# A change to a kernel

A Trainium2 kernel in Tile for eight cores. Each change is traced through the code before it is run; then its result is given, and at the end why.

## The inputs

From the reference program:

~~~python
kernel_name = 'mk_xattn_ffn_d1_seqx_r4_3fc444'
~~~

The reference program's inputs, by name, type and shape, before any split over the cores:

~~~text
x: bfloat16 [128, 128, 256]
ctx_1024: bfloat16 [128, 128, 256]
L0_xattn_Wq: bfloat16 [256, 256]
L0_xattn_Wk: bfloat16 [256, 256]
L0_xattn_Wv: bfloat16 [256, 256]
L0_xattn_lambda_q1: bfloat16 [8]
L0_xattn_lambda_q2: bfloat16 [8]
L0_xattn_lambda_k1: bfloat16 [8]
L0_xattn_lambda_k2: bfloat16 [8]
L0_ffn_gate_w: bfloat16 [16, 256]
L0_ffn_w_gate: bfloat16 [16, 256, 128]
L0_ffn_w_up: bfloat16 [16, 256, 128]
L0_ffn_w_down: bfloat16 [16, 128, 256]
L0_ffn_ws_gate: bfloat16 [256, 128]
L0_ffn_ws_up: bfloat16 [256, 128]
L0_ffn_ws_down: bfloat16 [128, 256]
~~~

## The kernel

This version passes the check below. Parts that the changes do not touch are left out, as marked.

~~~python
from collections import deque
import concourse.bass as bass
import concourse.tile as tile
from concourse import mybir
from concourse.replica_groups import CoreAddress, get_dma_mask_from_physical, logical_to_physical_core_id
BF = mybir.dt.bfloat16
F16 = mybir.dt.float16
F32 = mybir.dt.float32
U32 = mybir.dt.uint32
I32 = mybir.dt.int32
ACT = mybir.ActivationFunctionType
ALU = mybir.AluOpType
AX = mybir.AxisListType
P = 128
NB = 16
D = 256
NE = 16
GROUPS = [[2 * g, 2 * g + 1] for g in range(8)]
R_LO = 1e-30
CHUNKS = [list(range(0, 8)), list(range(8, 13)), list(range(13, 16))]
def input_shard_spec():
    s = ("core_a", "core_b", "hbm")
    return {"x": (s, None, None), "ctx_1024": (s, None, None)}
def to_rank0(arm):
    phys = logical_to_physical_core_id(arm.logical - arm.logical % 8, arm.pa.node_id)
    a = CoreAddress.from_physical(phys)
    return a.pnc, a.rid, get_dma_mask_from_physical(arm.pa.phys, phys)
def kernel(tc, ins, outs):
# ... lines 29 to 32 left out
    with ExitStack() as es:
        ET = mybir.EngineType
        es.enter_context(tc.manual_schedule(engines={ET.PE, ET.Activation, ET.DVE, ET.Pool}))
        cp = es.enter_context(tc.tile_pool(name="const", bufs=1))
        pp = es.enter_context(tc.tile_pool(name="persist", bufs=1))
        wk = es.enter_context(tc.tile_pool(name="work", bufs=2))
        es_att = ExitStack()
        dp = es.enter_context(tc.tile_pool(name="dram", bufs=1, space=bass.MemoryType.DRAM))
        ps_sc = es.enter_context(tc.tile_pool(name="ps_sc", bufs=3, space=bass.MemoryType.PSUM))
        ps_av = es.enter_context(tc.tile_pool(name="ps_av", bufs=2, space=bass.MemoryType.PSUM))
        ps_ms = es.enter_context(tc.tile_pool(name="ps_ms", bufs=3, space=bass.MemoryType.PSUM))
        ap_ = es_att.enter_context(tc.tile_pool(name="attn", bufs=1))
        wa = es_att.enter_context(tc.tile_pool(name="wattn", bufs=2))
        def ms(name, dt=F32, parts=P):
            return ps_ms.tile([parts, 512 if dt == F32 else 1024], dt, tag="ms", name=name)
        x_sb = pp.tile([P, NB, D], BF, name="x_sb")
        ctx_sb = ap_.tile([P, NB, D], BF, name="ctx_sb")
        wnat = {nm: ap_.tile([P, 2, D], BF, name="nat" + nm) for nm in ("Wq", "Wk", "Wv")}
        def ldx(gi, qx_, qc_):
            lo, hi = GROUPS[gi][0], GROUPS[gi][-1] + 1
            qx_.dma_start(x_sb[:, lo:hi, :], x_in[lo:hi].rearrange("b t d -> t b d"))
            qc_.dma_start(ctx_sb[:, lo:hi, :], ctx_in[lo:hi].rearrange("b t d -> t b d"))
        def ldw(nm, q):
            q.dma_start(wnat[nm][:], ins["L0_xattn_" + nm][:, :].rearrange("(c p) i -> p c i", p=P))
        ldx(0, nc.sync, nc.scalar)
        ldw("Wq", nc.sync)
        ldw("Wk", nc.scalar)
        ldw("Wv", nc.sync)
        lv = ap_.tile([P, 4, 8], BF, name="lv")
        for i, nm in enumerate(("lambda_q1", "lambda_k1", "lambda_q2", "lambda_k2")):
            nc.scalar.dma_start(lv[:, i, :], ins["L0_xattn_" + nm].rearrange("(o n) -> o n", o=1).to_broadcast([P, 8]))
        ldx(1, nc.sync, nc.sync)
        ldx(2, nc.sync, nc.sync)
        gnat = ap_.tile([NE, D], BF, name="gnat")
        nc.sync.dma_start(gnat[:], ins["L0_ffn_gate_w"][:, :])
        wgu = [cp.tile([P, NE + 1, 2, P], BF, name=f"wgu{z}") for z in range(2)]
        wd = cp.tile([P, NE + 1, D], BF, name="wd")
        ones = cp.tile([P, P], BF, name="ones")
        nc.vector.memset(ones[:], 1.0)
        onesh = cp.tile([P, P], F16, name="onesh")
        nc.vector.memset(onesh[:], 1.0)
        ident = cp.tile([P, P], BF, name="ident")
        nc.gpsimd.affine_select(ident[:], ones[:], pattern=[[1, P]], compare_op=ALU.is_equal, fill=0.0, base=0, channel_multiplier=-1)
        identh = cp.tile([P, P], F16, name="identh")
        nc.gpsimd.affine_select(identh[:], onesh[:], pattern=[[1, P]], compare_op=ALU.is_equal, fill=0.0, base=0, channel_multiplier=-1)
        mh = cp.tile([P, 4], F32, name="mh")
        nc.vector.memset(mh[:], -0.5)
        Va = ap_.tile([P, 8, NE, 17], BF, name="Va")
        nc.vector.memset(Va[:, :, :, 16:17], 1.0)
        Qx = [pp.tile([P, 8, 2, 256], BF, name=f"Qx{i}") for i in range(3)]
        nc.vector.memset(Qx[0][:], 0.0)
        nc.gpsimd.memset(Qx[1][:], 0.0)
        nc.vector.memset(Qx[2][:], 0.0)
        su = cp.tile([P, P], BF, name="su")
        lti = cp.tile([NE, NE], BF, name="lti")
        io = cp.tile([P, NE], F32, name="io")
        iot = cp.tile([NE, 40], F32, name="iot")
        zt = cp.tile([P, D], F16, name="zt")
        jm = cp.tile([P, 8], F32, name="jm")
        WT = {}
        def wtrans(nm):
            wt = cp.tile([P, 2, D], BF, name="T" + nm)
            pt = ms("ptw", BF)
            for kk in range(2):
                for c in range(2):
                    nc.tensor.transpose(pt[:, kk * D + c * P:kk * D + (c + 1) * P], wnat[nm][:, c, kk * P:(kk + 1) * P], ident[:])
            if nm == "Wv":
                nc.vector.tensor_copy(wt[:].rearrange("p k d -> p (k d)"), pt[:, 0:512])
            else:
                nc.scalar.copy(
                    wt[:].rearrange("p k (g i j) -> p (k g) i j", i=8, j=8),
                    pt[:, 0:512].rearrange("p (g j i) -> p g i j", i=8, j=8))
            WT[nm] = wt
        def late_setup():
            nc.vector.memset(zt[:], 0.0)
            nc.gpsimd.affine_select(su[:], ones[:], pattern=[[1, P]], compare_op=ALU.is_gt, fill=0.0, base=0, channel_multiplier=-1)
            yield
            nc.gpsimd.affine_select(lti[:], ones[0:NE, 0:NE], pattern=[[1, NE]], compare_op=ALU.is_ge, fill=0.0, base=0, channel_multiplier=-1)
            nc.gpsimd.iota(io[:], pattern=[[1, NE]], base=0, channel_multiplier=0, allow_small_or_imprecise_dtypes=True)
            nc.gpsimd.iota(iot[:], pattern=[[P, 40]], base=0, channel_multiplier=0, allow_small_or_imprecise_dtypes=True)
            nc.vector.reduce_sum(jm[:], ident[:].rearrange("p (a j) -> p j a", j=8), axis=AX.X)
            yield
        def late_loads():
            for gi in range(3, len(GROUPS)):
                ldx(gi, nc.sync, nc.sync)
                yield from rest(3)
            for h in range(2):
                for z, nm in ((0, "w_gate"), (1, "w_up")):
                    yield from rest(3)
                    nc.sync.dma_start(wgu[z][:, 8 * h:8 * h + 8, :, :].rearrange("p e c m -> p e (c m)"), ins["L0_ffn_" + nm][8 * h:8 * h + 8].rearrange("e (p c) m -> p e (c m)", c=2))
                yield from rest(3)
                nc.sync.dma_start(wd[:, 8 * h:8 * h + 8, :], ins["L0_ffn_w_down"][8 * h:8 * h + 8].rearrange("e m h -> m e h"))
            yield from rest(2)
            nc.sync.dma_start(wgu[0][:, NE, :, :].rearrange("p c m -> p (c m)"), ins["L0_ffn_ws_gate"][:, :].rearrange("(p c) m -> p (c m)", c=2))
            nc.sync.dma_start(wgu[1][:, NE, :, :].rearrange("p c m -> p (c m)"), ins["L0_ffn_ws_up"][:, :].rearrange("(p c) m -> p (c m)", c=2))
            nc.sync.dma_start(wd[:, NE, :], ins["L0_ffn_ws_down"][:, :])
            for c2 in range(2):
                for q in range(0, TMs[c2], 8):
                    yield from rest(3)
                    n = min(8, TMs[c2] - q)
                    nc.sync.dma_start(xsd[c2][P * q:P * (q + n), :].rearrange("(p s) d -> p s d", p=P), zt[:].unsqueeze(1).to_broadcast([P, n, D]))
        x1 = pp.tile([P, NB, D], F32, name="x1")
        xn2 = pp.tile([P, NB, D], F16, name="xn2")
        xn2T = pp.tile([P, 2, NB * P], F16, name="xn2T")
        ob = xn2[:].bitcast(BF)
        st1 = pp.tile([P, NB, 6], F32, name="st1")
        mv1 = pp.tile([P, NB, 2], F32, name="mv1")
        ve1 = pp.tile([P, NB], F32, name="ve1")
        nm1 = pp.tile([P, NB], F32, name="nm1")
        nm2 = pp.tile([P, NB], F32, name="nm2")
        rs1 = pp.tile([P, NB], F32, name="rs1")
        st2 = pp.tile([P, NB, 6], F32, name="st2")
        mv2 = pp.tile([P, NB, 2], F32, name="mv2")
        ve2 = pp.tile([P, NB], F32, name="ve2")
        rs2 = pp.tile([P, NB], F32, name="rs2")
        Rall = pp.tile([P, NB, 32], F32, name="Rall")
        lamn = cp.tile([P, 1], F32, name="lamn")
        gwT = cp.tile([P, 2, NE], BF, name="gwT")
        def small_setup():
            lp = ap_.tile([P, 2, 8], F32, name="lp")
            nc.vector.tensor_mul(lp[:, 0, :], lv[:, 0, :], lv[:, 1, :])
            nc.vector.tensor_mul(lp[:, 1, :], lv[:, 2, :], lv[:, 3, :])
            ls = ap_.tile([P, 2], F32, name="ls")
            nc.vector.reduce_sum(ls[:], lp[:], axis=AX.X)
            le = ap_.tile([P, 2], F32, name="le")
            nc.scalar.activation(le[:], ls[:], ACT.Exp)
            nc.vector.tensor_sub(lamn[:], le[:, 1:2], le[:, 0:1])
            nc.vector.tensor_scalar(lamn[:], lamn[:], -0.8, None, ALU.add)
            yield
            pt = ms("ptg", BF)
            for kk in range(2):
                nc.tensor.transpose(pt[:, kk * NE:(kk + 1) * NE], gnat[:].rearrange("p (d two) -> p two d", two=2)[:, kk, :], ident[0:NE, 0:NE])
            nc.vector.tensor_copy(gwT[:], pt[:, 0:2 * NE].rearrange("p (k e) -> p k e", k=2))
            yield
        G = {}
        live = [0]
        done = [-1]
        tail = [False]
        def acq(n=1):
            while live[0] + n > 3:
                yield
            live[0] += n
        def rel(n=1):
            live[0] -= n
        slots = {"t": 2, "c": 4}
        def take(k):
            while slots[k] == 0:
                yield
            slots[k] -= 1
        def rest(n):
            for _ in range(n):
                yield
        def prep(gi):
            grp = GROUPS[gi]
            n = len(grp)
            b0 = grp[0]
            gs = slice(b0, b0 + n)
            for b in grp:
                nc.vector.bn_stats(st1[:, b, :], x_sb[:, b, :])
                nc.vector.bn_aggr(mv1[:, b, :], st1[:, b, :])
                yield
            nc.vector.tensor_scalar(ve1[:, gs], mv1[:, gs, 1], 1e-5, None, ALU.add)
            nc.gpsimd.tensor_tensor(rs1[:, gs], ve1[:, gs], mh[:, 0:n], ALU.pow)
            yield
            xT = wa.tile([P, 2, n * P], F16, tag="xT", name="xT")
            cT = wa.tile([P, 2, n * P], BF, tag="cT", name="cT")
# ... lines 199 to 210 left out
            for b in grp:
                xn = wa.tile([P, D], F16, bufs=4, name="xn")
# ... lines 213 to 228 left out
            QT = wa.tile([P, 2, n * P], BF, tag="QT", name="QT")
            KT = wa.tile([P, 2, n * P], BF, bufs=3, tag="KT", name="KT")
# ... lines 231 to 257 left out
        def scores(b, c, rr):
            qx, KT, bi = G[b]
            if c == 0 and rr == 0:
                cur[b] = (wa.tile([P, 32, P], BF, name="E"), wa.tile([P, 32, 16], F32, name="A"))
            E = cur[b][0]
            scs = []
            for r in range(2):
                sc = ps_sc.tile([P, 512], F32, tag="sc", name="sc")
                scs.append((r, sc))
                lo = 64 * r
                nc.tensor.matmul(
                    sc[:].rearrange("p (j t) -> p j t", j=4),
                    KT[lo:lo + 64, c, bi * P:(bi + 1) * P],
                    qx[lo:lo + 64, 4 * rr:4 * rr + 4, c, bi * P:(bi + 1) * P],
                    start=True, stop=True)
            for r, sc in scs:
                s0 = c * 16 + r * 8 + rr * 4
                nc.scalar.activation(E[:, s0:s0 + 4, :], sc[:].rearrange("p (j t) -> p j t", t=P), ACT.Exp, scale=0.35355339059327373)
        avt = {}
        def avs(b, c, rr):
            E, A = cur[b]
            va = Va[:, b % 8]
            if rr == 0:
                avt[b, c] = ps_av.tile([P, 16, 17], F32, tag="av", name="av")
            av = avt[b, c]
            for s in [*range(4 * rr, 4 * rr + 4), *range(8 + 4 * rr, 12 + 4 * rr)]:
                nc.tensor.matmul(av[:, s, :], E[:, c * 16 + s, :], va[:, c * 8 + s // 2, :], start=True, stop=True)
        def norm(b, c):
            A = cur[b][1]
            av = avt.pop((b, c))
            cs = slice(c * 16, c * 16 + 16)
            nc.vector.reciprocal(Rall[:, b, cs], av[:, :, 16])
            nc.vector.tensor_tensor(A[:, cs, :], av[:, :, 0:16], Rall[:, b, cs].unsqueeze(2).to_broadcast([P, 16, 16]), ALU.mult)
        posted = [-1]
        def post(b):
            A = cur.pop(b)[1]
            Av = A[:].rearrange("p (h two) d -> p h two d", two=2)
            yield
            t1 = wa.tile([P, 16, 16], F32, name="t1")
            nc.vector.scalar_tensor_tensor(t1[:], Av[:, :, 1, :], lamn[:, 0:1], Av[:, :, 0, :], ALU.mult, ALU.add)
            yield
            (nc.vector if tail[0] else nc.gpsimd).tensor_tensor(x1[:, b, :], t1[:].rearrange("p h d -> p (h d)"), x_sb[:, b, :], ALU.add)
            yield
            yield
            nc.vector.bn_stats(st2[:, b, :], x1[:, b, :])
            nc.vector.bn_aggr(mv2[:, b, :], st2[:, b, :])
            nc.vector.tensor_scalar(ve2[:, b:b + 1], mv2[:, b, 1:2], 1e-5, None, ALU.add)
            yield
            nc.gpsimd.tensor_tensor(rs2[:, b:b + 1], ve2[:, b:b + 1], mh[:, 0:1], ALU.pow)
# ... lines 307 to 321 left out
        def slow_batch(i):
            one = lambda t: t[:, bass.ds(i, 1), :].rearrange("p a d -> p (a d)")
            sw = lambda shape, dt, name: wa.tile(shape, dt, bufs=1, name="slow_" + name)
# ... lines 325 to 345 left out
            A = wk.tile([P, 32, 16], F32, tag="sil", name="slow_A")
            for c in range(2):
                for r in range(4):
# ... lines 349 to 358 left out
                    df = wk.tile([P, 4, P], F32, tag="sila", bufs=1, name="slow_df")
# ... lines 360 to 393 left out
        def guard(ci):
# ... lines 395 to 398 left out
            R = Rall[:, b0:b0 + nb, :].rearrange("p b s -> p (b s)")
            gd = pp.tile([P, 4], F32, name=f"gd{ci}")
            okb = pp.tile([P, 1], BF, name=f"okb{ci}")
            nc.vector.tensor_reduce(gd[:, 0:1], R, axis=AX.X, op=ALU.min)
            nc.vector.tensor_reduce(gd[:, 1:2], R, axis=AX.X, op=ALU.max)
            nc.vector.tensor_scalar(gd[:, 2:3], gd[:, 0:1], R_LO, None, ALU.is_ge)
            nc.vector.tensor_scalar(gd[:, 3:4], gd[:, 1:2], 1e30, None, ALU.is_le)
            nc.vector.tensor_tensor(okb[:], gd[:, 2:3], gd[:, 3:4], ALU.mult)
            yield
            yield from acq()
            pf = ms("pf")
            nc.tensor.matmul(pf[0:1, 0:1], okb[:], ones[:, 0:1], start=True, stop=True)
            yield
            fl = pp.tile([1, 1], I32, name=f"fl{ci}")
            nc.vector.tensor_scalar(fl[:], pf[0:1, 0:1], 127.5, None, ALU.is_lt)
            rel()
            yield
            yield from acq(3)
            fv = nc.values_load(fl[0:1, 0:1], engines=[ET.PE, ET.Activation, ET.DVE, ET.Pool, ET.SP], min_val=0, max_val=1, skip_runtime_bounds_check_because="the result of a comparison is 0 or 1")
            with tc.If(fv > 0):
                with tc.For_i(b0, b0 + nb) as i:
                    slow_batch(i)
            rel(3)
            guarded.append(ci)
            yield
        guarded = []
        fin_b = set()
        def gate(ci):
            bs = CHUNKS[ci]
            nb = len(bs)
            L = pp.tile([P, nb, NE], F32, name=f"L{ci}")
            M8 = pp.tile([P, nb, 8], F32, name=f"M8{ci}")
            I8 = pp.tile([P, nb, 8], U32, name=f"I8{ci}")
            yield from guard(ci)
            yield from acq()
            pl = ms("pl")
            for i, b in enumerate(bs):
                for kk in range(2):
                    nc.tensor.matmul(pl[:, i * NE:(i + 1) * NE], xn2T[:, kk, b * P:(b + 1) * P], gwT[:, kk, :], start=(kk == 0), stop=(kk == 1))
            yield
            nc.vector.tensor_copy(L[:].rearrange("p b e -> p (b e)"), pl[:, 0:nb * NE])
            rel()
            for i in range(nb):
                nc.vector.max(M8[:, i, :], L[:, i, :])
                if i % 3 == 2:
                    yield
            for i in range(nb):
                nc.vector.max_index(I8[:, i, :], M8[:, i, :], L[:, i, :])
                if i % 3 == 2:
                    yield
            If = pp.tile([P, nb, 2], F32, name=f"If{ci}")
            nc.vector.tensor_copy(If[:], I8[:, :, 0:2])
            m1 = pp.tile([P, nb, NE], BF, name=f"m1{ci}")
            m2 = pp.tile([P, nb, NE], BF, name=f"m2{ci}")
            iob = io[:].unsqueeze(1).to_broadcast([P, nb, NE])
            for m, i in ((m1, 0), (m2, 1)):
                nc.vector.tensor_tensor(m[:], iob, If[:, :, i:i + 1].to_broadcast([P, nb, NE]), ALU.is_equal)
            G["m", ci] = (m1, m2)
            sg = pp.tile([P, nb, 2], F32, name=f"sg{ci}")
            G["w", ci] = sg
            G["M8", ci] = M8
            yield
        def weights(ci):
            sg, M8 = G["w", ci], G["M8", ci]
            nb = len(CHUNKS[ci])
            nc.vector.tensor_scalar(sg[:], M8[:, :, 0:2], -1.0, 80.0, ALU.mult, ALU.min)
            yield
            nc.scalar.activation(sg[:], sg[:], ACT.Exp)
            yield
            nc.vector.tensor_scalar(sg[:], sg[:], 1.0, None, ALU.add)
            nc.vector.reciprocal(sg[:], sg[:])
            sm = pp.tile([P, nb], F32, name=f"sm{ci}")
            nc.vector.tensor_tensor(sm[:], sg[:, :, 0], sg[:, :, 1], ALU.add)
            yield
            nc.vector.tensor_scalar(sm[:], sm[:], 1e-20, None, ALU.add)
            nc.vector.reciprocal(sm[:], sm[:])
            nc.vector.scalar_tensor_tensor(sg[:], sm[:].unsqueeze(2).to_broadcast([P, nb, 2]), 2.5, sg[:], ALU.mult, ALU.mult)
            yield
        def act_h(pg, pu, n, h):
            if tail[0]:
                s = wk.tile([P, 512], BF, tag="sil", name="sil")
                nc.scalar.activation(s[:, 0:n], pg, ACT.Silu)
                yield
                nc.vector.tensor_tensor(h, s[:, 0:n], pu, ALU.mult)
            else:
                s = wk.tile([P, 512], F32, tag="sil", name="th")
                nc.scalar.activation(s[:, 0:n], pg, ACT.Tanh, scale=0.5)
                yield
                a = wk.tile([P, 512], F32, tag="sila", bufs=1, name="sila")
                nc.vector.scalar_tensor_tensor(a[:, 0:n], s[:, 0:n], 1.0, pg, ALU.add, ALU.mult)
                nc.vector.scalar_tensor_tensor(h, a[:, 0:n], 0.5, pu, ALU.mult, ALU.mult)
        def shared(ci, hsh):
            bs = CHUNKS[ci]
            for i in range(0, len(bs), 4):
                n = min(4, len(bs) - i) * P
                t0 = bs[i] * P
                yield from acq(2)
                pg, pu = ms("pg"), ms("pu")
                for pz, z in ((pg, 0), (pu, 1)):
                    for kk in range(2):
                        nc.tensor.matmul(pz[:, 0:n], wgu[z][:, NE, kk, :], xn2T[:, kk, t0:t0 + n], start=(kk == 0), stop=(kk == 1))
                yield
                yield from act_h(pg[:, 0:n], pu[:, 0:n], n, hsh[:, i * P:i * P + n])
                rel(2)
                yield
        TMs = [2 * len(c) + 15 for c in CHUNKS[:2]]
        xsd, yd = [], []
        for ci in range(2):
            xsd.append(dp.tile([TMs[ci] * P, D], F16, name=f"xsd{ci}"))
            yd.append(dp.tile([TMs[ci] * P, D], BF, name=f"yd{ci}"))
        def par(gens, width):
            act = []
            gens = deque(gens)
            while gens or act:
                if gens and len(act) < width:
                    act.append(gens.popleft())
                for g in list(act):
                    if next(g, "end") == "end":
                        act.remove(g)
                yield
        def tiles(ci, t0, n, xs, et, yv):
            yield from take("t")
            yield from acq()
            pt = ms("pxs", F16)
            for i in range(n):
                for kk in range(2):
                    nc.tensor.transpose(pt[:, kk * 512 + i * P:kk * 512 + (i + 1) * P], xs[:, t0 % 8 + i, :].rearrange("p (d two) -> p two d", two=2)[:, kk, :], identh[:])
            yield
            xsT = wk.tile([P, 2, 512], F16, name="xsT")
            nc.vector.tensor_copy(xsT[:, :, 0:n * P], pt[:].rearrange("p (k t) -> p k t", k=2)[:, :, 0:n * P])
            rel()
            yield
            yield from acq(2)
            ev = []
            for i in range(n):
                ev.append(nc.values_load(et[0:1, t0 + i:t0 + i + 1], engines=[ET.PE], min_val=0, max_val=NE - 1, skip_runtime_bounds_check_because="clamped to 15 by the min above and a count of true comparisons is never negative"))
            pg, pu = ms("pg"), ms("pu")
            for pz, z in ((pg, 0), (pu, 1)):
                for i in range(n):
                    for kk in range(2):
                        nc.tensor.matmul(pz[:, i * P:(i + 1) * P], wgu[z][:, bass.ds(ev[i], 1), kk, :].rearrange("p a m -> p (a m)"), xsT[:, kk, i * P:(i + 1) * P], start=(kk == 0), stop=(kk == 1))
                yield
            h = wk.tile([P, 512], BF, name="h")
            yield from act_h(pg[:, 0:n * P], pu[:, 0:n * P], n * P, h[:, 0:n * P])
            rel(2)
            yield
            Y = wk.tile([P, 4, D], BF, name="Y")
            for i in range(0, n, 2):
                m = min(2, n - i)
                yield from acq()
                py = ms("py")
                for q in range(m):
                    nc.tensor.matmul(py[:, q * D:(q + 1) * D], h[:, (i + q) * P:(i + q + 1) * P], wd[:, bass.ds(ev[i + q], 1), :].rearrange("p a h -> p (a h)"), start=True, stop=True)
                yield
                nc.scalar.copy(Y[:, i:i + m, :], py[:, 0:m * D].rearrange("p (s d) -> p s d", d=D))
                rel()
            nc.sync.dma_start(yv[:, t0:t0 + n, :], Y[:, 0:n, :])
            slots["t"] += 1
            yield
        def comb(ci, i, b, slu, hsh):
            sg = G["w", ci]
            yield from take("c")
            Yg = wk.tile([P, 2, D], BF, bufs=4, name="Yg")
            dg = wk.tile([P, 2, P], BF, bufs=4, name="dg")
            for k in range(2):
                nc.gpsimd.indirect_dma_start(Yg[:, k, :], None, yd[ci][:], bass.IndirectOffsetOnAxis(slu[:, k, i:i + 1], 0))
                nc.vector.tensor_scalar(dg[:, k, :], ident[:], sg[:, i, k:k + 1], None, ALU.mult)
                yield
            yield from rest(3 if tail[0] else 6)
            yield from acq()
            po = ms("po")
            nc.tensor.matmul(po[:, 0:D], hsh[:, i * P:(i + 1) * P], wd[:, NE, :], start=True, stop=False)
            for k in range(2):
                nc.tensor.matmul(po[:, 0:D], dg[:, k, :], Yg[:, k, :], start=False, stop=(k == 1))
            yield
            nc.vector.tensor_tensor(ob[:, b, :], po[:, 0:D], x1[:, b, :], ALU.add)
            fin_b.add(b)
            slots["c"] += 1
            rel()
            yield
        def sparse(ci):
            bs = CHUNKS[ci]
            nb = len(bs)
            T = 2 * nb + 15
            yield from gate(ci)
            m1, m2 = G["m", ci]
            M = pp.tile([P, nb, NE], BF, name=f"M{ci}")
            nc.vector.tensor_tensor(M[:], m1[:], m2[:], ALU.add)
            yield
            yield from acq()
            pc = ms("pc", parts=NE)
            for i in range(nb):
                nc.tensor.matmul(pc[:, 0:P], M[:, i, :], ones[:], start=(i == 0), stop=(i == nb - 1))
            yield
            md = pp.tile([NE, P], I32, name=f"md{ci}")
            nc.vector.tensor_scalar(md[:], pc[:, 0:P], 127.0, None, ALU.add)
            rel()
            nc.vector.tensor_scalar(md[:], md[:], -128, None, ALU.bitwise_and)
            nt = pp.tile([NE, P], BF, name=f"nt{ci}")
            nc.vector.tensor_copy(nt[:], md[:])
            yield
            yield from acq(2)
            pr = ms("pr")
            nc.tensor.matmul(pr[:, 0:nb * NE], su[:], M[:].rearrange("p b e -> p (b e)"), start=True, stop=False)
            for i in range(nb - 1):
                nc.tensor.matmul(pr[:, (i + 1) * NE:nb * NE].rearrange("p (b e) -> p b e", e=NE), ones[:], M[:, i:i + 1, :].to_broadcast([P, nb - 1 - i, NE]), start=False, stop=False)
            nc.tensor.matmul(pr[:, 0:nb * NE].rearrange("p (b e) -> p b e", e=NE), nt[:], su[0:NE, 0:NE].unsqueeze(1).to_broadcast([NE, nb, NE]), start=False, stop=True)
            pcum = ms("pcum", parts=NE)
            nc.tensor.matmul(pcum[:, 0:T], lti[:], nt[:, 0:T], start=True, stop=True)
            yield
            prv = pr[:, 0:nb * NE].rearrange("p (b e) -> p b e", e=NE)
            sl = pp.tile([P, 2, nb], F32, name=f"sl{ci}")
            tmps = []
            for k, m in enumerate((m1, m2)):
                tmp = wk.tile([P, 8, NE], F32, name="tmp")
                nc.vector.tensor_tensor(tmp[:, 0:nb, :], m[:], prv, ALU.mult)
                tmps.append(tmp)
            cm = pp.tile([NE, T], BF, name=f"cm{ci}")
            nc.vector.tensor_tensor(cm[:], pcum[:, 0:T], iot[:, 0:T], ALU.is_le)
            rel(2)
            for k in range(2):
                nc.vector.reduce_sum(sl[:, k, :], tmps[k][:, 0:nb, :], axis=AX.X)
            slu = pp.tile([P, 2, nb], U32, name=f"slu{ci}")
            nc.vector.tensor_copy(slu[:], sl[:])
            yield
            yield from acq()
            pe = ms("pe")
            nc.tensor.matmul(pe[0:1, 0:T], ones[0:NE, 0:1], cm[:], start=True, stop=True)
            yield
            et = pp.tile([1, T], I32, name=f"et{ci}")
            nc.vector.tensor_scalar(et[:], pe[0:1, 0:T], 15.0, None, ALU.min)
            rel()
            hsh = pp.tile([P, nb * P], BF, name=f"hsh{ci}")
            def scat():
                sct = []
                for i, b in enumerate(bs):
                    for k in range(2):
                        ins_ = nc.gpsimd.indirect_dma_start(xsd[ci][:], bass.IndirectOffsetOnAxis(slu[:, k, i:i + 1], 0), xn2[:, b, :], None)
                        for o in sct:
                            tc.declare_no_dep(getattr(ins_, "ins", ins_), getattr(o, "ins", o), reason="every scatter of a chunk writes slots of its own")
                        sct.append(ins_)
                        yield
                        if not tail[0]:
                            yield
                yield from rest(3 if tail[0] else 6)
            def rest_of():
                yield from weights(ci)
                yield from shared(ci, hsh)
            yield from par([scat(), rest_of()], 2)
            xv = xsd[ci][0:T * P, :].rearrange("(s p) d -> p s d", p=P)
            xss = []
            for lo in range(0, T, 8):
                hi = min(T, lo + 8)
                xs = wk.tile([P, 8, D], F16, bufs=4, tag="xs", name="xs")
                nc.sync.dma_start(xs[:, 0:hi - lo, :], xv[:, lo:hi, :])
                xss.append(xs)
            yield from rest(3 if tail[0] else 6)
            yv = yd[ci][0:T * P, :].rearrange("(s p) d -> p s d", p=P)
            yield from par([tiles(ci, t0, min(4, T - t0), xss[t0 // 8], et, yv) for t0 in range(0, T, 4)], 2)
            yield from rest(3 if tail[0] else 6)
            yield from par([comb(ci, i, b, slu, hsh) for i, b in enumerate(bs)], 4)
        def dense(ci):
            bs = CHUNKS[ci]
            nb = len(bs)
            yield from gate(ci)
            yield from weights(ci)
            tail[0] = True
            m1, m2 = G["m", ci]
            sg = G["w", ci]
            route = pp.tile([P, nb, NE], BF, name="route")
            r2 = pp.tile([P, nb, NE], BF, name="r2")
            for m, k, d in ((m1, 0, route), (m2, 1, r2)):
                nc.vector.tensor_tensor(d[:], m[:], sg[:, :, k:k + 1].to_broadcast([P, nb, NE]), ALU.mult)
            nc.vector.tensor_tensor(route[:], route[:], r2[:], ALU.add)
            yield from acq()
            prt = ms("prt", BF, parts=NE)
            for i in range(nb):
                nc.tensor.transpose(prt[:, i * P:(i + 1) * P], route[:, i, :], ident[:])
            rT = pp.tile([NE, nb * P], BF, name="rT")
            nc.vector.tensor_copy(rT[:], prt[:, 0:nb * P])
            rel()
            rD = dp.tile([NE, nb * P], BF, name="rD")
            nc.sync.dma_start(rD[:], rT[:])
            N = nb * P
            rBs = [q[:].rearrange("p j c t -> p (j c t)")[:, 0:8 * N].rearrange("p (e t) -> p e t", e=8) for q in Qx[:2]]
            for hf in range(2):
                nc.sync.dma_start(rBs[hf], rD[8 * hf:8 * hf + 8, :].unsqueeze(0).to_broadcast([P, 8, N]))
            yield
            t0 = bs[0] * P
            pos = []
            def fin_down(e, h2):
                if e == NE:
                    for _ in range(2):
                        pos.append(ps_av.tile([P, 2, D], F32, tag="av", name="po"))
                for t in range(nb):
                    nc.tensor.matmul(pos[t // 2][:, t % 2, :], h2[:, t * P:(t + 1) * P], wd[:, e, :], start=(e == NE and t % 2 == 0), stop=(e == NE - 1 and (t % 2 == 1 or t == nb - 1)))
            pend = deque()
            for e in [NE, *range(NE)]:
                gu = [ps_sc.tile([P, 512], F32, tag="sc", name="gu") for _ in range(2)]
                for z in range(2):
                    for kk in range(2):
                        nc.tensor.matmul(gu[z][:, 0:N], wgu[z][:, e, kk, :], xn2T[:, kk, t0:t0 + N], start=(kk == 0), stop=(kk == 1))
                if len(pend) == 2:
                    fin_down(*pend.popleft())
                h2 = wk.tile([P, N], BF, bufs=3, name="h2")
                s = wk.tile([P, 512], BF, tag="sil", name="sil")
                nc.scalar.activation(s[:, 0:N], gu[0][:, 0:N], ACT.Silu)
                if e < NE:
                    nc.vector.tensor_tensor(h2[:], s[:, 0:N], gu[1][:, 0:N], ALU.mult)
                    nc.vector.tensor_tensor(h2[:], h2[:], rBs[e // 8][:, e % 8, :], ALU.mult)
                else:
                    nc.vector.tensor_tensor(h2[:], s[:, 0:N], gu[1][:, 0:N], ALU.mult)
                pend.append((e, h2))
                yield
            while pend:
                fin_down(*pend.popleft())
            for t, b in enumerate(bs):
                nc.vector.tensor_tensor(ob[:, b, :], pos[t // 2][:, t % 2, :], x1[:, b, :], ALU.add)
                fin_b.add(b)
        def run(g):
            for _ in g:
                pass
        posts, bg = [], []
        pgens = [prep(gi) for gi in range(1, len(GROUPS))]
        def rnd():
            for g in list(posts):
                if next(g, "end") == "end":
                    posts.remove(g)
            for g in pgens[:2]:
                if next(g, "end") == "end":
                    pgens.remove(g)
            for g in list(bg):
                if next(g, "end") == "end":
                    bg.remove(g)
        cur_g = [0]
        rn = [0]
        def dummy(n, src=None):
            for i in range(n):
                nc.tensor.matmul(warm[:, 0:P], ones[:], ones[:], start=True, stop=True)
# ... lines 738 to 743 left out
        for nm in ("Wq", "Wk", "Wv"):
# ... lines 745 to 753 left out
        for gi, grp in enumerate(GROUPS):
# ... lines 755 to 780 left out
        while 2 not in guarded:
            rnd()
        es_att.close()
        fin = es.enter_context(tc.tile_pool(name="fin", bufs=1))
# ... lines 785 to 787 left out
        evs = {b0: fin.tile([P, 8, nb, D], BF, name=f"ev{b0}")[:] for b0, nb in ((0, 8), (8, 5), (15, 1))}
        evs[13] = Qx[2][:].rearrange("p j c t -> p (j c t)").rearrange("p (r b d) -> p r b d", r=8, b=2)
        def send(k, cc):
            for arm in tc.SwitchCoreId([ET.Pool]):
                pid, rid, mask = to_rank0(arm)
                r = arm.logical % 8
                for b0, nb in pieces[k]:
                    cc.remote_dma(evs[b0][:, r].rearrange("p b d -> p (b d)"), ob[:, b0:b0 + nb, :].rearrange("p b d -> p (b d)"), remote_sem=cc.sems[k], pid=pid, routing_id=rid, dma_engine_mask=mask)
                if r == 0:
                    cc.wait_inc(cc.sems[k], len(pieces[k]) * (4 * 16 + 4 * 8), acquire=[evs[b0] for b0, _ in pieces[k]])
            with tc.If(pid0 < 1):
                for b0, nb in pieces[k]:
                    for i in range(nb):
                        nc.sync.dma_start(ov[:, :, b0 + i, :], evs[b0][:, :, i, :])
# ... lines 802 to 809 left out
~~~

## The check

Each version is built for the chip and then run in the instruction-level simulator with its race detector on. The run must end, and the outputs must be finite and agree with the reference within bounds. A version can fail by a data race, a semaphore race, a deadlock, NaN or inf, wrong values, a read of memory that it has not written, or a refusal by the build. The simulator fills memory that was never written with NaN and refuses most reads of bytes that still belong to an earlier tile. Tile gives a tile its slot at its first write; tiles of one tag take their slots in the order in which the code first writes them, while other ready work may be reordered; a deadlock over slots is found when the kernel is built. The race detector takes semaphore waits and drains, with what follows from them, as order. Queue order serves between TensorE's matmuls and transposes, except in the row-tile case below; on another engine it does not order a compute instruction's write after an earlier compute instruction's read, whatever the distance. It also counts as data races, when nothing orders them, two engines on one PSUM bank and 32-partition quadrant, reads included; two matmuls from different row tiles of one tiling mode into one bank and quadrant; and two Pool instructions in which different Q7 cores both read or both write the same 16 partitions, the cores being counted from each operand's start partition. A wait on an engine's compute instruction covers its earlier compute instructions. Most reads of SBUF or PSUM bytes last written under another tensor's name are refused, padding included.

## Change 1, to the kernel above

~~~diff
--- before.py
+++ after.py
@@ -38,9 +38,9 @@
         wk = es.enter_context(tc.tile_pool(name="work", bufs=2))
         es_att = ExitStack()
         dp = es.enter_context(tc.tile_pool(name="dram", bufs=1, space=bass.MemoryType.DRAM))
-        ps_sc = es.enter_context(tc.tile_pool(name="ps_sc", bufs=3, space=bass.MemoryType.PSUM))
+        ps_sc = es.enter_context(tc.tile_pool(name="ps_sc", bufs=4, space=bass.MemoryType.PSUM))
         ps_av = es.enter_context(tc.tile_pool(name="ps_av", bufs=2, space=bass.MemoryType.PSUM))
-        ps_ms = es.enter_context(tc.tile_pool(name="ps_ms", bufs=3, space=bass.MemoryType.PSUM))
+        ps_ms = es.enter_context(tc.tile_pool(name="ps_ms", bufs=2, space=bass.MemoryType.PSUM))
         ap_ = es_att.enter_context(tc.tile_pool(name="attn", bufs=1))
         wa = es_att.enter_context(tc.tile_pool(name="wattn", bufs=2))
         def ms(name, dt=F32, parts=P):
@@ -67,6 +67,7 @@
         nc.sync.dma_start(gnat[:], ins["L0_ffn_gate_w"][:, :])
         wgu = [cp.tile([P, NE + 1, 2, P], BF, name=f"wgu{z}") for z in range(2)]
         wd = cp.tile([P, NE + 1, D], BF, name="wd")
+        wd_warm = wnat["Wq"][:, 0, :]
         ones = cp.tile([P, P], BF, name="ones")
         nc.vector.memset(ones[:], 1.0)
         onesh = cp.tile([P, P], F16, name="onesh")
@@ -113,23 +114,32 @@
             nc.vector.reduce_sum(jm[:], ident[:].rearrange("p (a j) -> p j a", j=8), axis=AX.X)
             yield
         def late_loads():
+            hold = lambda ap: nc.gpsimd.memset(ap, 0.0)
             for gi in range(3, len(GROUPS)):
+                b0 = GROUPS[gi][0]
+                hold(x_sb[0:1, b0, 0:1])
+                hold(ctx_sb[0:1, b0, 0:1])
                 ldx(gi, nc.sync, nc.sync)
                 yield from rest(3)
             for h in range(2):
                 for z, nm in ((0, "w_gate"), (1, "w_up")):
                     yield from rest(3)
+                    hold(wgu[z][0:1, 8 * h, 0, 0:1])
                     nc.sync.dma_start(wgu[z][:, 8 * h:8 * h + 8, :, :].rearrange("p e c m -> p e (c m)"), ins["L0_ffn_" + nm][8 * h:8 * h + 8].rearrange("e (p c) m -> p e (c m)", c=2))
                 yield from rest(3)
+                hold(wd[0:1, 8 * h, 0:1])
                 nc.sync.dma_start(wd[:, 8 * h:8 * h + 8, :], ins["L0_ffn_w_down"][8 * h:8 * h + 8].rearrange("e m h -> m e h"))
             yield from rest(2)
+            for t in (wgu[0][0:1, NE, 0, 0:1], wgu[1][0:1, NE, 0, 0:1], wd[0:1, NE, 0:1]):
+                hold(t)
             nc.sync.dma_start(wgu[0][:, NE, :, :].rearrange("p c m -> p (c m)"), ins["L0_ffn_ws_gate"][:, :].rearrange("(p c) m -> p (c m)", c=2))
             nc.sync.dma_start(wgu[1][:, NE, :, :].rearrange("p c m -> p (c m)"), ins["L0_ffn_ws_up"][:, :].rearrange("(p c) m -> p (c m)", c=2))
             nc.sync.dma_start(wd[:, NE, :], ins["L0_ffn_ws_down"][:, :])
             for c2 in range(2):
                 for q in range(0, TMs[c2], 8):
-                    yield from rest(3)
+                    yield from rest(6)
                     n = min(8, TMs[c2] - q)
+                    hold(zt[0:1, 0:1])
                     nc.sync.dma_start(xsd[c2][P * q:P * (q + n), :].rearrange("(p s) d -> p s d", p=P), zt[:].unsqueeze(1).to_broadcast([P, n, D]))
         x1 = pp.tile([P, NB, D], F32, name="x1")
         xn2 = pp.tile([P, NB, D], F16, name="xn2")
@@ -169,16 +179,16 @@
         done = [-1]
         tail = [False]
         def acq(n=1):
-            while live[0] + n > 3:
+            while live[0] + n > 2:
                 yield
             live[0] += n
         def rel(n=1):
             live[0] -= n
-        slots = {"t": 2, "c": 4}
-        def take(k):
-            while slots[k] == 0:
-                yield
-            slots[k] -= 1
+        slots = {"t": 2, "c": 4, "g": 1, "sc": 4}
+        def take(k, n=1):
+            while slots[k] < n:
+                yield
+            slots[k] -= n
         def rest(n):
             for _ in range(n):
                 yield
@@ -278,13 +288,14 @@
             E, A = cur[b]
             va = Va[:, b % 8]
             if rr == 0:
-                avt[b, c] = ps_av.tile([P, 16, 17], F32, tag="av", name="av")
-            av = avt[b, c]
+                avt[b, c] = ps_av.tile([P, 512], F32, tag="av", name="av")
+            av = avt[b, c][:, 0:272].rearrange("p (s d) -> p s d", d=17)
             for s in [*range(4 * rr, 4 * rr + 4), *range(8 + 4 * rr, 12 + 4 * rr)]:
                 nc.tensor.matmul(av[:, s, :], E[:, c * 16 + s, :], va[:, c * 8 + s // 2, :], start=True, stop=True)
+            nc.tensor.matmul(avt[b, c][:, 272:512], ident[:], wd_warm[:, 0:240], start=True, stop=True)
         def norm(b, c):
             A = cur[b][1]
-            av = avt.pop((b, c))
+            av = avt.pop((b, c))[:, 0:272].rearrange("p (s d) -> p s d", d=17)
             cs = slice(c * 16, c * 16 + 16)
             nc.vector.reciprocal(Rall[:, b, cs], av[:, :, 16])
             nc.vector.tensor_tensor(A[:, cs, :], av[:, :, 0:16], Rall[:, b, cs].unsqueeze(2).to_broadcast([P, 16, 16]), ALU.mult)
@@ -413,15 +424,16 @@
             nc.vector.tensor_scalar(fl[:], pf[0:1, 0:1], 127.5, None, ALU.is_lt)
             rel()
             yield
-            yield from acq(3)
+            yield from acq(2)
             fv = nc.values_load(fl[0:1, 0:1], engines=[ET.PE, ET.Activation, ET.DVE, ET.Pool, ET.SP], min_val=0, max_val=1, skip_runtime_bounds_check_because="the result of a comparison is 0 or 1")
             with tc.If(fv > 0):
                 with tc.For_i(b0, b0 + nb) as i:
                     slow_batch(i)
-            rel(3)
+            rel(2)
             guarded.append(ci)
             yield
         guarded = []
+        tiled = []
         fin_b = set()
         def gate(ci):
             bs = CHUNKS[ci]
@@ -474,33 +486,48 @@
             nc.vector.reciprocal(sm[:], sm[:])
             nc.vector.scalar_tensor_tensor(sg[:], sm[:].unsqueeze(2).to_broadcast([P, nb, 2]), 2.5, sg[:], ALU.mult, ALU.mult)
             yield
-        def act_h(pg, pu, n, h):
+        def glu(mm, n, h):
             if tail[0]:
+                yield from take("sc", 2)
+                pg, pu = [ps_sc.tile([P, 512], F32, tag="sc", name=nm) for nm in ("pg", "pu")]
+                mm(0, pg)
+                mm(1, pu)
+                yield
                 s = wk.tile([P, 512], BF, tag="sil", name="sil")
-                nc.scalar.activation(s[:, 0:n], pg, ACT.Silu)
-                yield
-                nc.vector.tensor_tensor(h, s[:, 0:n], pu, ALU.mult)
+                nc.scalar.activation(s[:, 0:n], pg[:, 0:n], ACT.Silu)
+                yield
+                nc.vector.tensor_tensor(h, s[:, 0:n], pu[:, 0:n], ALU.mult)
+                slots["sc"] += 2
             else:
+                yield from take("g")
+                yield from acq()
+                pg = ms("pg")
+                mm(0, pg)
+                yield
                 s = wk.tile([P, 512], F32, tag="sil", name="th")
-                nc.scalar.activation(s[:, 0:n], pg, ACT.Tanh, scale=0.5)
+                nc.scalar.activation(s[:, 0:n], pg[:, 0:n], ACT.Tanh, scale=0.5)
                 yield
                 a = wk.tile([P, 512], F32, tag="sila", bufs=1, name="sila")
-                nc.vector.scalar_tensor_tensor(a[:, 0:n], s[:, 0:n], 1.0, pg, ALU.add, ALU.mult)
-                nc.vector.scalar_tensor_tensor(h, a[:, 0:n], 0.5, pu, ALU.mult, ALU.mult)
+                nc.vector.scalar_tensor_tensor(a[:, 0:n], s[:, 0:n], 1.0, pg[:, 0:n], ALU.add, ALU.mult)
+                rel()
+                yield
+                yield from acq()
+                pu = ms("pu")
+                mm(1, pu)
+                yield
+                nc.vector.scalar_tensor_tensor(h, a[:, 0:n], 0.5, pu[:, 0:n], ALU.mult, ALU.mult)
+                rel()
+                slots["g"] += 1
+            yield
         def shared(ci, hsh):
             bs = CHUNKS[ci]
             for i in range(0, len(bs), 4):
                 n = min(4, len(bs) - i) * P
                 t0 = bs[i] * P
-                yield from acq(2)
-                pg, pu = ms("pg"), ms("pu")
-                for pz, z in ((pg, 0), (pu, 1)):
+                def mm(z, pz):
                     for kk in range(2):
                         nc.tensor.matmul(pz[:, 0:n], wgu[z][:, NE, kk, :], xn2T[:, kk, t0:t0 + n], start=(kk == 0), stop=(kk == 1))
-                yield
-                yield from act_h(pg[:, 0:n], pu[:, 0:n], n, hsh[:, i * P:i * P + n])
-                rel(2)
-                yield
+                yield from glu(mm, n, hsh[:, i * P:i * P + n])
         TMs = [2 * len(c) + 15 for c in CHUNKS[:2]]
         xsd, yd = [], []
         for ci in range(2):
@@ -528,20 +555,16 @@
             nc.vector.tensor_copy(xsT[:, :, 0:n * P], pt[:].rearrange("p (k t) -> p k t", k=2)[:, :, 0:n * P])
             rel()
             yield
-            yield from acq(2)
             ev = []
-            for i in range(n):
-                ev.append(nc.values_load(et[0:1, t0 + i:t0 + i + 1], engines=[ET.PE], min_val=0, max_val=NE - 1, skip_runtime_bounds_check_because="clamped to 15 by the min above and a count of true comparisons is never negative"))
-            pg, pu = ms("pg"), ms("pu")
-            for pz, z in ((pg, 0), (pu, 1)):
+            h = wk.tile([P, 512], BF, name="h")
+            def mm(z, pz):
+                if not ev:
+                    for i in range(n):
+                        ev.append(nc.values_load(et[0:1, t0 + i:t0 + i + 1], engines=[ET.PE], min_val=0, max_val=NE - 1, skip_runtime_bounds_check_because="clamped to 15 by the min above and a count of true comparisons is never negative"))
                 for i in range(n):
                     for kk in range(2):
                         nc.tensor.matmul(pz[:, i * P:(i + 1) * P], wgu[z][:, bass.ds(ev[i], 1), kk, :].rearrange("p a m -> p (a m)"), xsT[:, kk, i * P:(i + 1) * P], start=(kk == 0), stop=(kk == 1))
-                yield
-            h = wk.tile([P, 512], BF, name="h")
-            yield from act_h(pg[:, 0:n * P], pu[:, 0:n * P], n * P, h[:, 0:n * P])
-            rel(2)
-            yield
+            yield from glu(mm, n * P, h[:, 0:n * P])
             Y = wk.tile([P, 4, D], BF, name="Y")
             for i in range(0, n, 2):
                 m = min(2, n - i)
@@ -597,14 +620,12 @@
             nt = pp.tile([NE, P], BF, name=f"nt{ci}")
             nc.vector.tensor_copy(nt[:], md[:])
             yield
-            yield from acq(2)
+            yield from acq()
             pr = ms("pr")
             nc.tensor.matmul(pr[:, 0:nb * NE], su[:], M[:].rearrange("p b e -> p (b e)"), start=True, stop=False)
             for i in range(nb - 1):
                 nc.tensor.matmul(pr[:, (i + 1) * NE:nb * NE].rearrange("p (b e) -> p b e", e=NE), ones[:], M[:, i:i + 1, :].to_broadcast([P, nb - 1 - i, NE]), start=False, stop=False)
             nc.tensor.matmul(pr[:, 0:nb * NE].rearrange("p (b e) -> p b e", e=NE), nt[:], su[0:NE, 0:NE].unsqueeze(1).to_broadcast([NE, nb, NE]), start=False, stop=True)
-            pcum = ms("pcum", parts=NE)
-            nc.tensor.matmul(pcum[:, 0:T], lti[:], nt[:, 0:T], start=True, stop=True)
             yield
             prv = pr[:, 0:nb * NE].rearrange("p (b e) -> p b e", e=NE)
             sl = pp.tile([P, 2, nb], F32, name=f"sl{ci}")
@@ -613,9 +634,15 @@
                 tmp = wk.tile([P, 8, NE], F32, name="tmp")
                 nc.vector.tensor_tensor(tmp[:, 0:nb, :], m[:], prv, ALU.mult)
                 tmps.append(tmp)
+            rel()
+            yield
+            yield from acq()
+            pcum = ms("pcum", parts=NE)
+            nc.tensor.matmul(pcum[:, 0:T], lti[:], nt[:, 0:T], start=True, stop=True)
+            yield
             cm = pp.tile([NE, T], BF, name=f"cm{ci}")
             nc.vector.tensor_tensor(cm[:], pcum[:, 0:T], iot[:, 0:T], ALU.is_le)
-            rel(2)
+            rel()
             for k in range(2):
                 nc.vector.reduce_sum(sl[:, k, :], tmps[k][:, 0:nb, :], axis=AX.X)
             slu = pp.tile([P, 2, nb], U32, name=f"slu{ci}")
@@ -653,8 +680,14 @@
                 nc.sync.dma_start(xs[:, 0:hi - lo, :], xv[:, lo:hi, :])
                 xss.append(xs)
             yield from rest(3 if tail[0] else 6)
+            while not tail[0]:
+                yield
+            if ci == 1:
+                while 0 not in tiled:
+                    yield
             yv = yd[ci][0:T * P, :].rearrange("(s p) d -> p s d", p=P)
             yield from par([tiles(ci, t0, min(4, T - t0), xss[t0 // 8], et, yv) for t0 in range(0, T, 4)], 2)
+            tiled.append(ci)
             yield from rest(3 if tail[0] else 6)
             yield from par([comb(ci, i, b, slu, hsh) for i, b in enumerate(bs)], 4)
         def dense(ci):
@@ -680,6 +713,8 @@
             rD = dp.tile([NE, nb * P], BF, name="rD")
             nc.sync.dma_start(rD[:], rT[:])
             N = nb * P
+            while 1 not in tiled:
+                yield
             rBs = [q[:].rearrange("p j c t -> p (j c t)")[:, 0:8 * N].rearrange("p (e t) -> p e t", e=8) for q in Qx[:2]]
             for hf in range(2):
                 nc.sync.dma_start(rBs[hf], rD[8 * hf:8 * hf + 8, :].unsqueeze(0).to_broadcast([P, 8, N]))
@@ -694,6 +729,7 @@
                     nc.tensor.matmul(pos[t // 2][:, t % 2, :], h2[:, t * P:(t + 1) * P], wd[:, e, :], start=(e == NE and t % 2 == 0), stop=(e == NE - 1 and (t % 2 == 1 or t == nb - 1)))
             pend = deque()
             for e in [NE, *range(NE)]:
+                yield from take("sc", 2)
                 gu = [ps_sc.tile([P, 512], F32, tag="sc", name="gu") for _ in range(2)]
                 for z in range(2):
                     for kk in range(2):
@@ -708,6 +744,7 @@
                     nc.vector.tensor_tensor(h2[:], h2[:], rBs[e // 8][:, e % 8, :], ALU.mult)
                 else:
                     nc.vector.tensor_tensor(h2[:], s[:, 0:N], gu[1][:, 0:N], ALU.mult)
+                slots["sc"] += 2
                 pend.append((e, h2))
                 yield
             while pend:
~~~

### Trace

1. Hunks in order.
- ps_sc bufs 3→4, ps_ms 3→2; ps_av stays 2.
- `wd_warm = wnat["Wq"][:, 0, :]`, a view in the attn pool.
- `late_loads`: one-element Pool memsets before DMAs to x_sb, ctx_sb, wgu and wd, and on zt; the xsd fill rests 6 instead of 3.
- `acq` limit 2; `take` gets a count; slots "g":1 and "sc":4.
- `avs`: tile [P,512], with a warm matmul into columns 272:512.
- guard `acq(2)`; list `tiled`.
- `glu` replaces `act_h`, with ps_sc tiles in the tail and otherwise pg then pu from ms.
- pr and pcum are taken in turn.
- `sparse` waits for tail and, for chunk 1, for chunk 0 in `tiled`.
- `dense` waits for chunk 1 and takes "sc".

2. PSUM: 4+2+2 = 8 banks of 2 KiB, which is the whole partition. The av tile is 512×4 = 2048 bytes, one bank, and was already padded to one. No growth.

3. Does the warm matmul damage av? `nc.tensor.matmul(avt[b, c][:, 272:512], ident[:], wd_warm[:, 0:240], start=True, stop=True)`: stationary [128,128] bf16, moving [128,240] bf16, output 240 fp32 columns. Its start clears has_written over the whole bank; the PSUM page of the Trainium skill says that only bits are cleared, never data. Every av product is itself start=True, stop=True, so no partial sum is waiting on a bit. With rr=0 the slots 0-3 and 8-11 are written, with rr=1 the slots 4-7 and 12-15; both times the warm columns are rewritten on TensorE. DVE in `norm` reads columns 0:272 of the same bank. Tile serializes a same-bank pair of two engines within one tensor, so the read waits for the last warm matmul too. Nobody reads 272:512.

4. Is wd_warm initialised and alive? `ldw("Wq", nc.sync)` writes all of it under the same tile, before any avs. The attn pool closes after `while 2 not in guarded`, with attention already past. Closed by `es_att.close()` standing behind that loop.

5. Holds. `hold(x_sb[0:1, b0, 0:1])` writes 2 bytes and the DMA then overwrites the same element: a write after write which Tile orders by semaphore. GROUPS[3] gives b0=6, GROUPS[7] gives 14; neither has been loaded at that point. wgu at 8h and NE, and wd at 8h and NE, are likewise overwritten whole by the next DMA. zt stays zero; the hold waits for the previous fill's read of zt and for late_setup's memset. All holds touch partition 0 through one Q7 core. Legal SBUF memsets.

6. Could the slower fill come after the scatter? Chunk sizes give TMs = 31 and 25, four fills each. Rests before the fills are 15+18+2 = 35 rounds; chunk 0's last fill comes at about 59 (was 47), chunk 1's at about 83 (was 59). A fill written after the scatters would wipe rows. The scatter of chunk 0 follows eight batches, post, guard, gate (about six rounds) and about eight rounds of sparse. Rounds per batch stand in the left-out driver. With four per batch the margin would be thin; with eight, ample. The old non-tail tiles path implies that 32 rounds of scatter, and tiles after it, fitted under the remaining attention, which points to more than four. Open, not a finding.

7. Can acq with limit 2 starve? The printed requests are 1, or 2 in guard. Non-tail glu holds "g" and one ms tile, releases pg before asking for pu, and never holds one while asking for another. pr is released before pcum is asked for. The tiles transpose and py hold one each. A guard asking for 2 needs live = 0; competing work is finite, as sparse parks at `while not tail[0]` with nothing held. prep and slow_batch are partly left out; their holds are not seen.

8. Wait cycle between generators? sparse(0) tiles need tail; dense sets `tail[0] = True` after gate and weights, before its `while 1 not in tiled`. Then sparse(0) appends 0, sparse(1) runs and appends 1, dense goes on. No cycle. dense has released prt by `rel()` before it waits.

9. xs slots: chunk 0 has T=31, four loads; chunk 1 has T=25, four loads; bufs=4. Chunk 1's loads may be written in code before some of chunk 0's transposes. Do they block? They wait for chunk 0's transposes, which precede chunk 1's on PE through `while 0 not in tiled`. Y stores also go on nc.sync, but SP is not in the manual_schedule set, so ready stores can be scheduled ahead of a load that has no slot. That closes the direct cycle.

10. But guard(2)'s `tc.If` is scheduled as a unit. Should chunk 1's xs loads be written before it, they would need slots freed only after tail, behind it. Counting from batch 12's post: sparse(1) needs guard, gate and pre-scatter, about 18 rounds, then ten scatters of two rounds and six of rest, about 44 in all. guard(2) needs three more batches and a few rounds: 12 to 24 plus, at four to eight rounds per batch. The If comes first unless the hidden driver gives around 14 or more rounds per batch. Likely closed.

11. ps_sc counting. In the tail each glu takes two of four and returns them after the multiply; two tiles fit. dense takes two and returns them before its own yield. Attention's scores are all written before tail, since gate(2) follows them. Slots are returned only after the last read is written, so slot waits point backwards on every in-order engine.

12. Tag "sil" bufs 2: could a non-tail th and two tail sils interlock? th is read one round after it is written; a tail tile needs transposes, a copy and yields before its Silu, so th's read is already in DVE's order. "sila" is protected by "g". h: two tiles in flight, bufs 2. Closed.

13. `mm` closures: n and t0 in shared rebind only after glu finishes. ev is filled on the first `mm` call, before either matmul. In comb, `take("c")` still takes one. cm reads pcum after its matmul; sl reduces tmps that were written before pr's release. Correct.

14. Weighing: no certain fault on the printed lines. The riskiest places are the xsd fill timing (wrong values) and the xs loads against guard(2)'s If (deadlock), both depending on the left-out driver. The riskiest new access is the warm write into av's bank, closed by `start=True, stop=True` on every av product. The forecast is a pass, with deadlock as the chief alternative.

Verdict before the run: it passes the check (chance of passing: 64 in 100).

### Result

The version deadlocked.

~~~text
concourse.bass_interp.DeadlockException: Deadlock detected!
Tile slow_df_3211 (needed by I-3149, BassTileConditionalBlock from kernel.py::429) is waiting for a slot of tag 'sila' of pool 'work' (bufs=1); all of that tag's slots are held by sila_3140.
If the tiles on a line above must be live at the same time, raise bufs= for their tag or give some of them another tag.
Core 0, ins I-3467, BassTilePoolBoundary (release boundary of pool wattn) from kernel.py::820 deadlocked waiting for instruction I-3314, InstTensorCopy from kernel.py::378 to complete in instruction I-3467
Core 0, ins I-3467, BassTilePoolBoundary (release boundary of pool wattn) from kernel.py::820 deadlocked waiting for instruction I-3264, InstTensorScalarPtr from kernel.py::364 to complete in instruction I-3467
Core 0, ins I-3467, BassTilePoolBoundary (release boundary of pool wattn) from kernel.py::820 deadlocked waiting for instruction I-3214, InstActivation from kernel.py::373 to complete in instruction I-3467
Core 0, ins I-3467, BassTilePoolBoundary (release boundary of pool wattn) from kernel.py::820 deadlocked waiting for instruction I-3441, InstMatmult from kernel.py::381 to complete in instruction I-3467
Core 0, ins I-3467, BassTilePoolBoundary (release boundary of pool wattn) from kernel.py::820 deadlocked waiting for instruction I-3391, InstMatmult from kernel.py::366 to complete in instruction I-3467
Core 0, ins I-3467, BassTilePoolBoundary (release boundary of pool wattn) from kernel.py::820 deadlocked waiting for instruction I-3341, InstMatmult from kernel.py::376 to complete in instruction I-3467
Core 0, ins I-3467, BassTilePoolBoundary (release boundary of pool wattn) from kernel.py::820 deadlocked waiting for instruction I-3291, InstTensorTensor from kernel.py::385 to complete in instruction I-3467
[cut]
~~~

## Trying a fix

The message says that `slow_df`, needed by the conditional block at line 429, waits for the one slot of `sila`, held by `sila_3140`. Line 429 is `with tc.If(fv > 0):` in `guard`; which chunk it serves is not printed. In the non-tail branch of `glu`, `a` is written, then `rel()` and a yield come before its last reader, the second `scalar_tensor_tensor`. At that point `live[0]` can be 0, so `acq(2)` passes and the block is written before that reader. DVE keeps code order: the block waits for the slot, and its releasing reader stands behind the block. Formerly both DVE operations stood together while two banks were held. The lines about I-3467, the `wattn` boundary, are likely consequences; the rest is cut. A repair can keep `guard` out while `glu` owns `sila`. Its token "g" marks exactly that span, so taking it keeps the two-bank scheme.

~~~diff
--- before.py
+++ after.py
@@ -425,4 +425,5 @@
             rel()
             yield
+            yield from take("g")
             yield from acq(2)
             fv = nc.values_load(fl[0:1, 0:1], engines=[ET.PE, ET.Activation, ET.DVE, ET.Pool, ET.SP], min_val=0, max_val=1, skip_runtime_bounds_check_because="the result of a comparison is 0 or 1")
@@ -431,4 +432,5 @@
                     slow_batch(i)
             rel(2)
+            slots["g"] += 1
             guarded.append(ci)
             yield
~~~

With "g" taken before `acq(2)`, no `sila` tile has an unwritten reader when the block is written. A `glu` that owns "g" needs only one bank at a time and can finish; one that waits for "g" holds no bank, so the two counts form no cycle. No memory is added. The guard may come a few rounds later, which narrows the margin against chunk 1's `xs` loads. That order and the later `xsd` fills rest on the hidden driver and could show a second fault. Chance of passing: 77 in 100.

The patched version passed the check.

The pass confirms that keeping `guard` out while a non-tail `glu` owns "g" removes the deadlock, and that no second fault shows; the patched version was not run on a chip. The patch cures the fault. Little is given up: a `glu` that owns "g" mostly holds a bank, and `acq(2)` already kept the block out then. Apart from the faulty gap, the block loses only the place where such a `glu` still waits for its first bank. "Its token "g" marks exactly that span" is too narrow: "g" is taken before `pg = ms("pg")`, so it also covers the wait for a bank and the Tanh. A tag of its own for `slow_df` is another place, at the cost of SBUF; it was not tried.

## Why change 1 failed

The deciding rule: a conditional block is placed as one unit, so a tile that it needs must not wait for a slot whose last reader is written after the block on an engine that keeps code order and that the block also uses.

Before the change, both `scalar_tensor_tensor` calls stood together ahead of `rel(2)`, and `acq(3)` in `guard` needed the whole count, so no block could be written between the tile's write and its last read.

On a chip. The build stops while the instructions are being ordered, so no program exists and nothing reaches a chip.

The trace in hindsight. Step 12 closed the tag with `"sila" is protected by "g"`. That holds among the calls of `glu`, but the printed line `df = wk.tile([P, 4, P], F32, tag="sila", bufs=1, name="slow_df")` in `slow_batch` is a second user, and `guard` did not take "g". The printed lines show that the block can be written in the gap; that it was depends on the left-out driver's rounds, and the message's holder `sila_3140` shows it.

Step 7 correctly found that `glu` holds no ms tile while asking for another, but read this only as freedom from starvation. Steps 7 and 12 put side by side would have shown the gap.

Step 11's statement that slot waits point backwards covers "sc" alone and does not extend to "sila". Step 10 suspected the right block, the `tc.If` as one unit, but with the xs loads. Those loads and the xsd fills of step 6 stand unchanged in the patched version, which passed, so neither suspicion came true there.

To carry over. When a change puts yields and a released count between a tile's write and its last read, list every user of that tile's tag, bodies of conditional blocks included, and check that none can be written in the gap while fewer slots are free than it needs.
